# A change to a kernel

A Trainium2 kernel in raw Bass. Each change is traced through the code before it is run; then its result is given, and at the end why.

## The inputs

From the reference program:

~~~python
kernel_name = 'mk_decoder_postln_d1_seqx_r4_93de76'
~~~

The reference program's inputs, by name, type and shape:

~~~text
x: float32 [8, 256, 512]
ctx_2048: float32 [8, 256, 512]
L0_attn_Wq: float32 [512, 512]
L0_attn_Wk: float32 [512, 512]
L0_attn_Wv: float32 [512, 512]
L0_attn_Wo: float32 [512, 512]
L0_attn_Wdown: float32 [32, 32]
L0_attn_Wup: float32 [32, 32]
L0_xattn_decay: float32 [1, 16, 1]
L0_ffn_gate_cp: float32 [8134]
L0_ffn_up_cp: float32 [8134]
L0_ffn_down_cp: float32 [8134]
~~~

## The kernel

This version passes the check below. Parts that the changes do not touch are left out, as marked.

~~~python
import numpy as np
import concourse.bass as bass
from concourse import mybir
from contextlib import ExitStack
F32 = mybir.dt.float32
F32R = mybir.dt.float32r
U8 = mybir.dt.uint8
I32 = mybir.dt.int32
ALU = mybir.AluOpType
ACT = mybir.ActivationFunctionType
AX = mybir.AxisListType
P = 128
B, T, D = 8, 256, 512
H, DH = 16, 32
NTOK = B * T
TT = T // P
KT = D // P
MT = H * DH // P
# ... lines 19 to 27 left out
NG = 8
GROUP = INTER // NG
# ... lines 30 to 42 left out
def spline_tables():
# ... lines 44 to 71 left out
    by_hidden = (perm.reshape(RT, P)[tile_.reshape(-1)].T, np.tile(c_.reshape(1, -1), (P, 1)),
# ... lines 73 to 136 left out
    top = ExitStack()
    def sem(name):
        return top.enter_context(nc.semaphore(name))
    def sb(name, shape, dt=F32, stack=top):
        return stack.enter_context(nc.sbuf_tensor(name, shape, dt))
    x_v = x_d.rearrange("b (t p) d -> p b t d", p=P)
    out_v = out_d.rearrange("b (t p) d -> p (b t) d", p=P)
    x2_d = nc.dram_tensor("x2", [P, NTOK // P, D], F32).ap()
    with top:
        program(nc, sem, sb, top, x_v, xT_d, ctxT_d, (wq_d, wkT_d, wvT_d, woT_d, diag_d), decay_d,
                (windows_d, coef_hidden_d, coef_out_d), (moments_d, makers_d, masks_d), x2_d, out_v)
def program(nc, sem, sb, top, x_v, xT_d, ctxT_d, weights_d, decay_d, spline_d, ffn_d, x2_d, out_v):
    wq_d, wkT_d, wvT_d, woT_d, diag_d = weights_d
    windows_d, coef_hidden_d, coef_out_d = spline_d
    moments_d, makers_d, masks_d = ffn_d
# ... lines 152 to 158 stand in the diff
    ident = sb("ident", [P, P])
    splD = [sb(f"spline_coef_T_{n}", [P, NG, GROUP], F32R) for n in ("gate", "up")]
    downD = sb("spline_coef_T_down", [P, JT, 2, D], F32R)
    half = sb("constants", [P, 3, BT])
    const = half[:, :, 0:TT]
    r1a = sb("residual_odd", [P, TT, D])
    rs1 = sb("recurrence_plus_one", [P, TT, D])
    st6, mv = sb("bn_stats", [P, 2, TT, 6]), sb("mean_var", [P, 2, TT, 2])
    ve, rstd, behind = sb("var_eps", [P, 2, TT]), sb("rstd", [P, 2, TT]), sb("behind", [P, 2])
    size, size1, scl, mu, q1, q2, keep, rkeep, e1, e2, e3 = (
        sb(n, [P, TT]) for n in "size size_one scale scaled_size q1 q2 keep rstd_kept eps1 eps2 eps3".split())
    mk_dn = [sb(f"makers_out{i}", [P, JT * P], F32R) for i in range(2)]
    ms_gu = [sb(f"masks_hidden{i}", [P, GROUP // 4], I32) for i in range(2)]
    ms_dn = [sb(f"masks_out{i}", [P, JT * D // 4], I32) for i in range(2)]
    wt = [sb(f"weights_now{i}", [P, GROUP]) for i in range(2)]
# ... lines 174 to 180 left out
    early, late = ExitStack(), ExitStack()
    mk_gu = [sb(f"makers_hidden{i}", [P, 2 * P], F32R, early) for i in range(2)]
    rows = sb("spline_coef_rows", [P, ENT * 16], F32, early)
    windows = sb("spline_windows", [P, 3, 4, ENT], F32, early)
    coefs = [sb(f"spline_coef_{n}", [P, 4, ENT, 4], F32, early) for n in ("hidden", "out")]
    sums = sb("spline_sum", [P, ENT, 4], F32, early)
    term = sb("spline_term", [P, 2, ENT, 4], F32, early)
    early.close()
# ... lines 189 to 193 left out
    wgt = {n: (sb(f"w{n}_hi", [P, KT, D], F32R, attn), sb(f"w{n}_lo", [P, KT, D], F32R, attn)) for n in "qkvo"}
    xT = sb("xT_hi_lo", [P, 2, 2, KT, T], F32R, attn)
    xin = sb("xin_T", [P, KT, T], F32, attn)
    probs = sb("probs", [P, HG, TT, T], F32, attn)
    probsT = sb("probsT", [P, HG, TT, T], F32, attn)
    yT = sb("yT_hi", [P, MT, T], F32R, attn), sb("yT_lo", [P, MT, T], F32R, attn)
    V = sb("V", [P, TT, D], F32, attn)
    rsT = sb("recurrence_T", [P, KT, T], F32, attn)
    cin = sb("ctx_squared_T", [P, KT, T], F32, attn)
    xres = sb("xres", [P, TT, D], F32, attn)
    qk = [sb(f"{n}_heads", [P, MT, T], F32, attn) for n in "qk"]
    y = sb("heads_out", [P, T], F32, attn)
# ... lines 206 to 208 left out
    Rb = sb("inverse_by_query", [P, T], F32, attn)
# ... lines 210 to 220 left out
    def x2_of(b):
        return rs1 if b == B - 1 else x2b
# ... lines 223 to 225 left out
    wo_in = coefs[1][:].rearrange("p q n e -> p (q n e)").rearrange("p (m d) -> p m d", m=MT)
    wq_in = rows[:].rearrange("p (m d) -> p m d", m=MT)
    names = ("xin xres ctx dec "
             "q k v s t r y rs o "
             "xh qh kh vc exp pta ra yh csq rs1 "
             "xl max ptv yv yl ylp rinv rwide scan r1 bn1 mv1 x1 t2 bn2 mv2 x2 "
             "size size1 scl ts keep rkeep "
             "ve1 rstd1 e1 e2 e3 ve2 rstd2 x2st "
             "diag diagc foldq foldo kwh kwl qwh qwl vwh vwl owh owl "
             "tabs tabo mul sum dhi dlo spl spc "
             "fres xt fxh fxl f fh fl w wa ws wh wl wld "
# ... lines 237 to 251 left out
    def wait(eng, name, value):
        attend(eng, s[name], value)
    def three(out, w, x, first, last):
        (wh, wl), (xh, xl) = w, x
        nc.tensor.matmul(out, wh, xh, start=first, stop=False)
        nc.tensor.matmul(out, wh, xl, start=False, stop=False)
        return nc.tensor.matmul(out, wl, xh, start=False, stop=last)
    def x_of(nb, k):
        return [xT[:, nb % 2, h, k, :] for h in range(2)]
    WARM = 14
    def pe_warm(pe):
        pe.wait_ge(s_ident, 1)
        for i in range(WARM):
            nc.tensor.matmul(bank[4][:, 0:P], ident[:], ident[:], start=True, stop=True)
    def pe_diagonals(pe):
        pe.wait_ge(s_diag, 16)
        nc.tensor.matmul(MI[:, 0:P], diag[:, 0, :], diag[:, 0, :], start=True, stop=True)
        inc(nc.tensor.matmul(MI[:, P:2 * P], diag[:, 1, :], diag[:, 0, :], start=True, stop=True), "diag")
    def pe_first_k(pe):
        for k in range(KT):
# ... lines 272 to 278 stand in the diff
            if k == 1:
                pe_diagonals(pe)
    def pe_fold_q(pe, k):
        if k == 0:
            pe.wait_ge(s["diagc"], 2)
        if k % 2 == 0:
            pe.wait_ge(s_wq[k // 2], 16)
        for m in range(MT):
            last = nc.tensor.matmul(bank[4 + k][:, m * P:(m + 1) * P], wq_in[:, m, k * P:(k + 1) * P], fold_by[:, 0, :],
                                    start=True, stop=True)
        inc(last, "foldq")
    def pe_first_q(pe):
# ... lines 291 to 300 stand in the diff
        return three(VB[t][:], [x[:, t * P:(t + 1) * P] for x in x_of(nb, k)], [w[:, k, :] for w in wgt["v"]],
                     k == 0, k == KT - 1)
    def pe_first_v(pe, k):
        pe.wait_ge(s["vwh"], k + 1)
        pe.wait_ge(s["vwl"], k + 1)
        for t in range(TT):
            if k == 0:
                pe.wait_ge(s["qwl"], t + 1)
            last = pe_v_part(0, t, k)
            if k == KT - 1:
                inc(last, "v")
    def pe_fold_o(pe, m):
        if m == 0:
            pe.wait_ge(s_wo, 16)
            pe.wait_ge(s["qwl"], 3)
        elif m == 3:
            pe.wait_ge(s["owl"], 1)
        else:
            pe.wait_ge(s["vc"], 2)
        inc(nc.tensor.matmul(FOLD_O[m][:], fold_by[:, 1, :], wo_in[:, m, :], start=True, stop=True), "foldo")
    def spline_tiles(n, i):
        if n < 2:
            return range(4 * i, 4 * i + 4)
        return range(i, 16, 4)
# ... lines 325 to 341 stand in the diff
            if i == 0:
                pe.wait_ge(s["dlo"], n + 1)
            for at, t in enumerate(spline_tiles(n, i)):
                last = nc.tensor.transpose(out[:, at * P:(at + 1) * P], rows[:, t * P:(t + 1) * P], ident[:])
            inc(last, "spl")
# ... lines 347 to 353 stand in the diff
        elif b >= 4:
            wait(pe, "ws", 4 * (b - 4) + i + 1)
    def pe_project(pe, n, out, nb, m, part=range(KT)):
        for k in part:
# ... lines 358 to 403 stand in the diff
        wait(pe, "ptv", 12 * b + 3 * m)
        for t in range(TT):
            for g in range(HG):
                at = slice(g * DH, (g + 1) * DH)
                last = nc.tensor.matmul(S[g][:, t * T:(t + 1) * T], qk[0][at, m, t * P:(t + 1) * P],
                                        qk[1][at, m, :], start=True, stop=True)
                if t == TT - 1:
                    inc(last, "s")
    def pe_t(pe, b, m):
        if b == m == 0:
            pe.wait_ge(s_ident, 1)
        for g in range(HG):
            pe.wait_ge(s["exp"], 32 * b + 8 * m + 2 * g + 2)
            for kt in range(TT):
                for t in range(TT):
                    last = nc.tensor.transpose(S[g][:, kt * T + t * P:kt * T + (t + 1) * P],
                                               probs[:, g, t, kt * P:(kt + 1) * P], ident[:])
            inc(last, "t")
    def pe_r(pe, b, m):
        pe.wait_ge(s["rwide"], 4 * b + m + 1)
        wait(pe, "yv", 4 * b + m)
        for t in range(TT):
            last = nc.tensor.transpose(MI[:, T + t * P:T + (t + 1) * P], rwide[:, t, :], ident[:])
        inc(last, "r")
    def pe_pv(pe, b, m):
        pe.wait_ge(s["ra"], 4 * b + m + 1)
        if m == 0:
            pe.wait_ge(s["vc"], 2 * b + 2)
        for kt in range(TT):
            for g in range(HG):
                if kt == 0 and g == 0:
                    pe.wait_ge(s["pta"], 4 * b + m + 1)
                elif kt == 0:
                    pe.wait_ge(s["ptv"], 12 * b + 3 * m + g)
                h = HG * m + g
                last = nc.tensor.matmul(MI[g * DH:(g + 1) * DH, 0:T], V[:, kt, h * DH:(h + 1) * DH],
                                        probsT[:, g, kt, :], start=kt == 0, stop=kt == TT - 1)
        inc(last, "y")
    def pe_rs(pe, b, t):
        pe.wait_ge(s["scan"], 4 * b + 4)
        if b == B - 1:
            out = S[2 + t]
            wait(pe, "ptv", 12 * B)
# ... lines 447 to 453 stand in the diff
        for k in range(KT):
            last = nc.tensor.transpose(out[:, k * P:(k + 1) * P], rsT[:, k, t * P:(t + 1) * P], ident[:])
        inc(last, "rs")
    def o_bank(b, t):
        return S[t] if b == B - 1 else OB[t]
    def pe_o(pe, b, t):
        if b == B - 1:
            wait(pe, "pta", 4 * B)
            wait(pe, "ptv", 12 * B)
        else:
            pe.wait_ge(s["vc"], 2 * b + 3 + t)
        if b == 0 and t == 0:
            pe.wait_ge(s["owh"], MT)
            pe.wait_ge(s["owl"], MT)
        if t == 0:
            pe.wait_ge(s["yh"], 4 * b + 3)
            pe.wait_ge(s["ylp"], 3 * b + 3)
        for m in range(MT):
            if m == MT - 1 and t == 0:
                pe.wait_ge(s["yh"], 4 * b + 4)
                pe.wait_ge(s["yl"], b + 1)
            last = three(o_bank(b, t)[:], [v[:, m, t * P:(t + 1) * P] for v in yT], [w[:, m, :] for w in wgt["o"]],
                         m == 0, m == MT - 1)
        inc(last, "o")
    def pe_batch(pe, b):
        nb, proj, post = b + 1, b < B - 1, b > 0
        early, rest = range(0, 2), range(2, KT)
        if b == 0:
            pe_fold_o(pe, 0)
        else:
            pe_s(pe, b, 0)
            pe_o(pe, b - 1, 0)
            pe_o(pe, b - 1, 1)
        pe_t(pe, b, 0)
        if b == 0:
            pe_fold_o(pe, 1)
            pe_fold_o(pe, 2)
        if post:
            pe_rs(pe, b - 1, 0)
        pe_r(pe, b, 0)
        if post:
            pe_rs(pe, b - 1, 1)
        pe_extra(pe, b, 0)
        if b == 0:
# ... lines 498 to 556 stand in the diff
    def act_weight_hi(act, n, k):
        if n == "k":
            act.wait_ge(s_wk[k], 16)
            inc(nc.scalar.copy(wgt["k"][0][:, k, :], wk_in[:, k, :]), "kwh")
        elif n == "q":
            act.wait_ge(s["foldq"], k + 1)
            inc(nc.scalar.copy(wgt["q"][0][:, k, :], bank[4 + k][:]), "qwh")
        elif n == "v":
            act.wait_ge(s_wv[k // 2], 16)
            inc(nc.scalar.copy(wgt["v"][0][:, k, :], wv_in[:, k, :]), "vwh")
        else:
            act.wait_ge(s["foldo"], k + 1)
            inc(nc.scalar.copy(wgt["o"][0][:, k, :], FOLD_O[k][:]), "owh")
    def act_spline_hi(act, n):
        act.wait_ge(s["sum"], 4 * n + 4)
# ... lines 572 to 575 left out
    def act_qkh(act, nb, m, i, src=None):
        n = "qk"[i]
        act.wait_ge(s[n], 4 * nb + m + 1)
        wait(act, "s", 16 * nb - 12 + 4 * m)
        inc(nc.scalar.copy(qk[i][:, m, :], (src or (QB, KB)[i][m])[:, 0:T]), n + "h")
# ... lines 581 to 584 left out
    def act_exp(act, b, m):
        for g in range(HG):
            act.wait_ge(s["max"], 16 * b + 4 * m + g + 1)
            for t in range(TT):
                inc(nc.scalar.activation(probs[:, g, t, :], S[g][:, t * T:(t + 1) * T], ACT.Exp,
# ... lines 590 to 595 left out
    def act_heads(act, b, m):
# ... lines 597 to 600 left out
        inc(nc.scalar.copy(Rb[:], MI[:, T:2 * T]), "ra")
    def act_rs1(act, b):
        for t in range(TT):
            act.wait_ge(s["rs"], 2 * b + t + 1)
            wait(act, "t2", 2 * b)
            inc(nc.scalar.activation(rs1[:, t, :], (S[2 + t] if b == B - 1 else RB[t])[:], ACT.Copy, bias=1.0), "rs1")
# ... lines 607 to 611 left out
            act_job_hi(act, 4 * (b - 4) + i)
    def act_batch(act, b):
        nb, proj, post = b + 1, b < B - 1, b > 0
        act_exp(act, b, 0)
        act_extra_hi(act, b - 1, 3)
        if b == 0:
            act_v(act, 0, 0)
            act_v(act, 0, 1)
        act_heads(act, b, 0)
        if b == 0:
            for m in range(MT):
                act_weight_hi(act, "o", m)
        if post:
            act_rs1(act, b - 1)
        act_extra(act, b, 0)
# ... lines 627 to 656 stand in the diff
        act_extra_hi(act, b, 2)
        if not proj:
            nc.scalar.activation(silu_ready[:], nmax[:, 0, 0:1], ACT.Silu)
        act_heads(act, b, 3)
        if proj:
            act_extra(act, b, 3)
            act_v(act, nb, 0)
# ... lines 664 to 672 stand in the diff
            act_spline_hi(act, b)
    def dve_first_xl(dve, kp):
        dve.wait_ge(s["xh"], kp + 1)
        inc(nc.vector.tensor_tensor(xT[:, 0, 1, 2 * kp:2 * kp + 2, :], xin[:, 2 * kp:2 * kp + 2, :],
                                    xT[:, 0, 0, 2 * kp:2 * kp + 2, :].bitcast(F32), ALU.subtract), "xl")
    def dve_weight_lo(dve, n, k):
        hi, lo = (v[:, k, :] for v in wgt[n])
        dve.wait_ge(s[n + "wh"], k + 1)
        src = wk_in[:, k, :] if n == "k" else bank[4 + k][:] if n == "q" else FOLD_O[k][:]
        inc(nc.vector.tensor_tensor(lo, src, hi.bitcast(F32), ALU.subtract), n + "wl")
    def dve_extra(dve, b, i):
        if 1 <= b <= 3:
            n = b - 1
            dve.wait_ge(s["spl"], 4 * n + i + 1)
            o = splD[n][:, 2 * i:2 * i + 2, :].rearrange("p g k -> p (g k)") if n < 2 else downD[:, i // 2, i % 2, :]
            inc(nc.vector.tensor_copy(o, extra_bank(b, i)[:]), "spc")
        elif b >= 4:
            dve_job(dve, 4 * (b - 4) + i, extra_bank(b, i))
    def dve_y(dve, b, m):
# ... lines 692 to 697 left out
        inc(nc.vector.tensor_tensor(y[:], MI[:, 0:T], Rb[:], ALU.mult), "yv")
    def dve_yl(dve, b):
        dve.wait_ge(s["yh"], 4 * b + 4)
        inc(nc.vector.tensor_tensor(yT[1][:, MT - 1, :], y[:], yT[0][:, MT - 1, :].bitcast(F32), ALU.subtract), "yl")
    def dve_stats(dve, b, i):
        ready, r1 = ("r1", "ts")[i], r1_of(b)
        for t in range(TT):
            dve.wait_ge(s[ready], 2 * b + t + 1)
            inc(nc.vector.bn_stats(st6[:, i, t, :], r1[:, t, :]), f"bn{i + 1}")
# ... lines 707 to 719 left out
    def dve_r1(dve, b, t):
# ... lines 721 to 723 left out
        inc(nc.vector.tensor_tensor(r1_of(b)[:, t, :], o_bank(b, t)[:], xres[:, t, :], ALU.add), "r1")
# ... lines 725 to 740 left out
    def dve_batch(dve, b):
        proj, post = b < B - 1, b > 0
        dve_max(dve, b, 0)
        dve_extra(dve, b - 1, 3)
        if b >= 2:
            dve_stats(dve, b - 2, 1)
        if post:
            dve_r1(dve, b - 1, 0)
            dve_r1(dve, b - 1, 1)
        dve_inverse(dve, b, 0)
        dve_heads(dve, b, 0)
        if b == 0:
            for m in range(MT):
                dve_weight_lo(dve, "o", m)
        dve_y(dve, b, 0)
        dve_max(dve, b, 1)
        dve_extra(dve, b, 0)
        if post:
# ... lines 759 to 767 stand in the diff
        if not proj:
            dve_scan(dve, b, range(2))
        dve_inverse(dve, b, 2)
        dve_heads(dve, b, 2)
# ... lines 772 to 779 stand in the diff
        if post:
            dve_size(dve, b - 1)
        if not proj:
            dve_scan(dve, b, range(2, KT))
# ... lines 784 to 797 stand in the diff
            wait(dve, "rs", 2 * b)
        for k in part:
            inc(nc.vector.tensor_tensor_scan(rsT[:, k, :], dec[:, k:k + 1].to_broadcast([P, T]),
                                             cin[:, k, :], 0.0, ALU.mult, ALU.add), "scan")
    def pool_value_lo(pool, k):
        hi, lo = (v[:, k, :] for v in wgt["v"])
        pool.wait_ge(s["vwh"], k + 1)
        inc(nc.gpsimd.tensor_tensor(lo, wv_in[:, k, :], hi.bitcast(F32), ALU.subtract), "vwl")
# ... lines 806 to 812 stand in the diff
                                    xT[:, nb % 2, 0, at, :].bitcast(F32), ALU.subtract), "xl")
    def pool_csq(pool, b, kp):
        pool.wait_ge(s["ctx"], 16 * b + 16)
        part = cin[:, 2 * kp:2 * kp + 2, :]
        inc(nc.gpsimd.tensor_tensor(part, part, part, ALU.mult), "csq")
    def pool_yl(pool, b, m):
        pool.wait_ge(s["yh"], 4 * b + m + 1)
        inc(nc.gpsimd.tensor_tensor(yT[1][:, m, :], y[:], yT[0][:, m, :].bitcast(F32), ALU.subtract), "ylp")
    def pool_spline(pool, n, k):
        if n == k == 0:
            pool.wait_ge(s["tabs"], 32)
        if n == 2 and k == 0:
            pool.wait_ge(s["tabo"], 16)
        w = windows[:, n, k, :].rearrange("p (n o) -> p n o", o=1).to_broadcast([P, ENT, 4])
# ... lines 827 to 829 left out
        elif k >= 2:
# ... lines 831 to 850 left out
    def pool_times(pool, b):
        pool.wait_ge(s["rs1"], 2 * b + 2)
        for t in range(TT):
            pool.wait_ge(s["x1"], 2 * b + t + 1)
            v = r1_of(b)[:, t, :]
            inc(nc.gpsimd.tensor_tensor(v, v, rs1[:, t, :], ALU.mult), "t2")
# ... lines 857 to 885 left out
        wait(pool, "x2st", 16 * b)
        for t in range(TT):
            inc(nc.gpsimd.tensor_scalar(x2_of(b)[:, t, :], r1_of(b)[:, t, :], mv[:, 1, t, 0:1], rkeep[:, t:t + 1],
                                        ALU.subtract, ALU.mult), "x2")
    def pool_extra(pool, b, i):
        if b >= 4:
            pool_job_lo(pool, 4 * (b - 4) + i)
    def pool_batch(pool, b):
        post, spline = b > 0, b < 3
        if 1 <= b <= 3:
            pool_spline_lo(pool, b - 1)
        if b == 0:
            pool_x(pool, 1, 0)
            pool_x(pool, 1, 1)
# ... lines 900 to 908 stand in the diff
        pool_extra(pool, b, 0)
        if post:
            pool_norm1(pool, b - 1)
        if spline:
# ... lines 913 to 918 stand in the diff
            pool_spline(pool, b, 1)
            pool_spline(pool, b, 2)
        pool_yl(pool, b, 2)
        pool_extra(pool, b, 2)
        if spline:
            pool_spline(pool, b, 3)
        if post:
            pool_scaled(pool, b - 1)
    def sp_batch(sp, b):
        if b + 3 < B:
            sp.wait_ge(s["xl"], 2 * b + 6)
            inc(sp.dma_start(xin[:], xT_d[b + 3]), "xin", 16)
        elif b == B - 2:
            wait(sp, "xl", 2 * B)
            for t in range(2):
                sp_x2in(sp, 0, t)
        if b == B - 1:
            wait(sp, "r1", 2 * b)
# ... lines 937 to 943 left out
        wait(sp, "r1", 2 * b)
# ... lines 945 to 960 left out
    def pe_job(pe, i, out):
# ... lines 962 to 970 left out
        for piece, (w_, x_) in enumerate(by):
            last = nc.tensor.matmul(out[:, piece * GROUP:(piece + 1) * GROUP], w_, x_, start=True, stop=True)
        inc(last, "w")
# ... lines 974 to 980 left out
    def dve_job(dve, i, src):
# ... lines 982 to 990 left out
        inc(nc.vector.copy_predicated(wt[i % 2][:], m, src[:, GROUP:2 * GROUP]), "ws")
    def act_job_hi(act, i):
        act.wait_ge(s["ws"], i + 1)
        if i == 2 * NG + 6 * 2 * JT:
            wait(act, "r1", 2 * B)
# ... lines 996 to 1003 left out
            pool_makers(pool, i // 2 + 2, True)
    def dve_job_lo(dve, i):
        hi, lo = job_parts(i)
        dve.wait_ge(s["wh"], i + 1)
        inc(nc.vector.tensor_tensor(lo, wt[i % 2][:], hi.bitcast(F32), ALU.subtract), "wld")
    def pool_makers_out(pool, g):
        wait(pool, "ws", 2 * NG + 2 * JT * (g - 1))
        pool_makers(pool, g, False)
    def pool_makers(pool, g, hidden):
        if hidden:
            pool.dma_start(mk_gu[g % 2][:], makers_d[g][:, 0:2 * P]).then_inc(s_mkg[g % 2], 16)
            pool.dma_start(ms_gu[g % 2][:], masks_d[g][:, 0:GROUP // 4]).then_inc(s_msg[g % 2], 16)
        else:
            pool.dma_start(mk_dn[g % 2][:], makers_d[g][:, 2 * P:]).then_inc(s_mkd[g % 2], 16)
# ... lines 1018 to 1027 stand in the diff
            wait(pe, "fxl", BT * n + t)
        for k in range(KT):
            last = nc.tensor.transpose(out[:, k * P:(k + 1) * P], x2in[:, t % 2, k * P:(k + 1) * P], ident[:])
        inc(last, "xt")
# ... lines 1032 to 1038 stand in the diff
    def dve_x2l(dve, n, t, src):
        dve.wait_ge(s["fxh"], BT * n + t + 1)
        inc(nc.vector.tensor_tensor(x2T[:, 1, :, t * P:(t + 1) * P], src[:].rearrange("p (k t) -> p k t", k=KT),
                                    x2T[:, 0, :, t * P:(t + 1) * P].bitcast(F32), ALU.subtract), "fxl")
    def pe_features(pe, n, i, out):
# ... lines 1044 to 1053 stand in the diff
        for h in range(2):
            last = nc.tensor.matmul(out[:], moments[:, q, c, :], x2T[:, h, c, :], start=h == 0, stop=h == 1)
        inc(last, "f")
    def act_fh(act, n, i, src):
        q, c = divmod(i, CELLS)
        act.wait_ge(s["f"], NFT * n + i + 1)
        if q and c == 0:
            for gq in range(QUAD):
                act.wait_ge(s_feat[gq], 16 * CELLS * (n + 1))
        elif n and c == 0:
            for gq in range(QUAD):
                act.wait_ge(s_feat[QUAD + gq], 16 * CELLS * n)
        elif i == 0:
            act.wait_ge(s["spl"], 12)
            act.wait_ge(s["dlo"], 3)
        inc(nc.scalar.copy(by_cell[:, c, 0, :], src[:]), "fh")
    def dve_fl(dve, n, i, src):
        c = i % CELLS
        dve.wait_ge(s["fh"], NFT * n + i + 1)
        inc(nc.vector.tensor_tensor(by_cell[:, c, 1, :], src[:], by_cell[:, c, 0, :].bitcast(F32), ALU.subtract), "fl")
    def sp_features(sp, n, g, c):
        q, gq = divmod(g, QUAD)
        sp.wait_ge(s["fl"], NFT * n + CELLS * q + c + 1)
# ... lines 1077 to 1083 stand in the diff
        if t >= 2 or n:
            wait(sp, "xt", BT * n + t - 1)
        if t == 0:
            sp.wait_ge(s["x2st"], 32 * n + 32)
        sp.dma_start(x2in[:, t % 2, :], x2_d[:, BT * n + t, :]).then_inc(s_x2in[t % 2], 16)
    def pe_gate_up(pe, n, g, j):
        i = NG * n + g
        if j == 0:
            if n == g == 0:
                wait(pe, "wl", 2 * NG)
                wait(pe, "fl", CELLS)
            pe.wait_ge(s_feat[g], 16 * CELLS * (n + 1))
        for w, (bk, name) in enumerate(((G, "g"), (U, "u"))):
            wait(pe, "silu" if w == 0 else "hm", JT * i + j)
            o = slice(j * P, (j + 1) * P)
            inc(three(bk[:], (splD[w][:, g, o], w_lo[w][:, g, o]), [feat[:, g, h, :] for h in range(2)], True, True), name)
# ... lines 1100 to 1103 left out
    def pe_down(pe, step, t):
# ... lines 1105 to 1112 left out
        if g == 0 and n == 0:
            wait(pe, "r1", 2 * B)
            wait(pe, "rs1", 2 * B)
        elif g == 0:
            wait(pe, "add", BT * (n - 1) + t + 1)
        for j in range(JT):
            last = three(Dn[t][:], [hid[:, g % 2, h, j, t * P:(t + 1) * P] for h in range(2)], [dn[g][:, h, j, :] for h in range(2)],
                         g == 0 and j == 0, g == NG - 1 and j == JT - 1)
        if g == NG - 1:
            inc(last, "d")
        elif t == BT - 1:
            inc(last, "hused")
# ... lines 1125 to 1127 left out
    def pe_turn(pe, n, g, at):
        if n == 0 and (g, at) in OWN:
            pe_features(pe, 0, OWN[g, at], F)
        elif (g, at) in AHEAD and n < NB - 1:
            i = AHEAD[g, at]
            if i < BT:
                pe_xt(pe, n + 1, i, F)
            else:
                pe_features(pe, n + 1, i - BT, F)
    def act_turn(act, n, g, at):
        if n == 0 and (g, at) in OWN:
            act_fh(act, 0, OWN[g, at], F)
        elif (g, at) in AHEAD and n < NB - 1:
            i = AHEAD[g, at]
            if i < BT:
                act_x2h(act, n + 1, i, F)
            else:
                act_fh(act, n + 1, i - BT, F)
    def dve_turn(dve, n, g, at):
        if n == 0 and (g, at) in OWN:
            dve_fl(dve, 0, OWN[g, at], F)
        elif (g, at) in AHEAD and n < NB - 1:
            i = AHEAD[g, at]
            if i < BT:
                dve_x2l(dve, n + 1, i, F)
            else:
                dve_fl(dve, n + 1, i - BT, F)
# ... lines 1155 to 1157 left out
    def pe_fill(pe, n, g, k):
        i = job_of(n, g, k)
        if i is not None:
            wait(pe, "ws", i)
# ... lines 1162 to 1199 left out
    def act_hh(act, n, g, j):
        i = NG * n + g
        act.wait_ge(s["hm"], JT * i + j + 1)
        if j == 0:
            if g >= 2:
                wait(act, "hused", (NG - 1) * n + g - 1)
            elif g == 1:
# ... lines 1207 to 1260 left out
    def dve_step(dve, n, g):
# ... lines 1262 to 1290 left out
        if n == 0:
            if g == 0:
                dve_stats(dve, B - 1, 0)
            elif g == 2:
                dve_size(dve, B - 1)
            elif g == 3:
                dve_stats(dve, B - 1, 1)
        elif g == 1:
            for t in range(BT):
                dve_out_stats(dve, n - 1, t)
        elif g == 2:
            dve_out_aggr(dve, n - 1)
        elif g == 3:
# ... lines 1304 to 1317 left out
        else:
            wait(pool, "out", 16 * BT * n)
        inc(pool.dma_start(res[:], x2_d[:, BT * n:BT * n + BT, :]), "fres", 16)
    with nc.Block() as block:
        @block.tensor
        def _(pe):
            pe_warm(pe)
            pe_first_k(pe)
            for k in range(KT):
                pe_fold_q(pe, k)
            pe_first_q(pe)
            pe_first_v(pe, 0)
            pe_first_v(pe, 1)
            pe_s(pe, 0, 0)
            pe_first_v(pe, 2)
# ... lines 1333 to 1341 stand in the diff
            pe.wait_ge(s["ws"], 2 * NG + 1)
            pe_job(pe, 2 * NG + 1, X)
            pe_o(pe, B - 1, 1)
            pe.wait_ge(s["ws"], 2 * NG + 2)
            pe_job(pe, 2 * NG + 2, X)
            for n in range(NB):
                for g in range(NG):
                    pe_step(pe, n, g)
            for t in range(BT):
                pe_down(pe, (NB - 1, NG - 1), t)
        @block.scalar
        def _(act):
            for kp in range(2):
                act.dma_start(xin[:, 2 * kp:2 * kp + 2, :], xT_d[0][:, 2 * kp:2 * kp + 2, :]).then_inc(s_xin0[kp], 16)
            act_first_xh(act, 0)
            act_weight_hi(act, "k", 0)
            act_weight_hi(act, "k", 1)
            act_first_xh(act, 1)
            act_weight_hi(act, "k", 2)
            act_weight_hi(act, "k", 3)
# ... lines 1362 to 1379 stand in the diff
                act_job_hi(act, i)
            for n in range(NB):
                for g in range(NG):
                    act_step(act, n, g)
        @block.vector
        def _(dve):
            dve_first_xl(dve, 0)
            dve_weight_lo(dve, "k", 0)
            dve_weight_lo(dve, "k", 1)
            dve_first_xl(dve, 1)
            dve_weight_lo(dve, "k", 2)
            dve_weight_lo(dve, "k", 3)
            for k in range(KT):
                dve_weight_lo(dve, "q", k)
# ... lines 1394 to 1400 stand in the diff
            dve_r1(dve, B - 1, 1)
            dve_job(dve, 2 * NG + 2, X)
            for n in range(NB):
                for g in range(NG):
                    dve_step(dve, n, g)
            for t in range(BT):
                dve_add(dve, NB - 1, t)
                dve_out_stats(dve, NB - 1, t)
                dve.wait_ge(s["bn"], BT * (NB - 1) + t + 1)
                inc(nc.vector.bn_aggr(fmv[:, t, :], fst6[:, t, :]), "mv")
                if t:
                    dve_out(dve, NB - 1, t - 1)
            dve_out(dve, NB - 1, BT - 1)
        @block.gpsimd
# ... lines 1415 to 1459 left out
        def _(sp):
# ... lines 1461 to 1470 left out
            sp.wait_ge(s["xl"], 2)
# ... lines 1472 to 1476 left out
            sp.wait_ge(s["xl"], 4)
            inc(sp.dma_start(xin[:], xT_d[2]), "xin", 16)
            sp.wait_ge(s["foldo"], MT)
# ... lines 1480 to 1508 left out
def kernel(**inputs):
# ... lines 1510 to 1514 left out
    def by_feature(v):
        return v.transpose(0, 2, 1).reshape(B, KT, P, T).transpose(0, 2, 1, 3)
# ... lines 1517 to 1523 left out
    arrays = {"x": x, "xT": by_feature(x), "ctxT": by_feature(ctx), "Wq": by_row(wq), "WkT": by_row(wk.T),
              "WvT": by_row(wv.T), "WoT": by_row(wo.T),
              "diagonals": np.stack([diagonal(wdown.T), diagonal(wup)], 1),
              "decay": np.repeat(decay.reshape(KT, HG), DH, 1).T,
# ... lines 1528 to 1531 left out
    args.append(nc.dram_tensor("out_x", (B, T, D), F32, kind="ExternalOutput").ap())
# ... lines 1533 to 1535 left out
~~~

## The check

Each version is built for the chip and then run in the instruction-level simulator with its race detector on. The run must end, and the outputs must be finite and agree with the reference within bounds. A version can fail by a data race, a semaphore race, a deadlock, NaN or inf, wrong values, a read of memory that it has not written, or a refusal by the build. The simulator fills memory that was never written with NaN and refuses most reads of bytes that still belong to an earlier tile.

## Change 1, to the kernel above

~~~diff
--- before.py
+++ after.py
@@ -152,7 +152,7 @@
     bank = [top.enter_context(nc.psum_tensor(f"bank{i}", [P, 512], F32)) for i in range(8)]
     S, MI = bank[0:4], bank[7]
     A_, B_, C_ = bank[4:7]
-    QB, KB = (C_, B_, B_, A_), (A_, C_, C_, B_)
+    QB, KB = (B_, A_, C_, B_), (C_, B_, A_, C_)
     VB, OB, RB = (A_, B_), (A_, B_), (C_, A_)
     FOLD_O, XB = (C_, B_, A_, C_), (B_, A_, C_, C_)
     Dn, G, U, F, X = bank[0:4], bank[4], bank[5], bank[6], bank[7]
@@ -272,7 +272,7 @@
             pe.wait_ge(s["kwh"], k + 1)
             pe.wait_ge(s["kwl"], k + 1)
             pe.wait_ge(s["xl"], k // 2 + 1)
-            for m in range(MT):
+            for m in range(2):
                 last = three(bank[m][:, 0:T], [w[:, k, m * P:(m + 1) * P] for w in wgt["k"]], x_of(0, k), k == 0, k == KT - 1)
                 if k == KT - 1:
                     inc(last, "k")
@@ -291,10 +291,8 @@
         for k in range(KT):
             pe.wait_ge(s["qwh"], k + 1)
             pe.wait_ge(s["qwl"], k + 1)
-            for m in range(MT):
-                if k == 0:
-                    pe.wait_ge(s["kh"], m + 1)
-                last = three(bank[m][:, 0:T], [w[:, k, m * P:(m + 1) * P] for w in wgt["q"]], x_of(0, k), k == 0, k == KT - 1)
+            for m in range(2):
+                last = three(bank[2 + m][:, 0:T], [w[:, k, m * P:(m + 1) * P] for w in wgt["q"]], x_of(0, k), k == 0, k == KT - 1)
                 if k == KT - 1:
                     inc(last, "q")
     def pe_v_part(nb, t, k):
@@ -325,17 +323,14 @@
     def pe_extra(pe, b, i):
         if b == 0:
             return
-        nb = b + 1
         if i == 0:
             wait(pe, "r1", 2 * b)
-        elif b == B - 1:
-            wait(pe, "fl" if i == 3 else "fxl", 1 if i == 3 else 2 * i - 1)
         elif i == 1:
-            pe.wait_ge(s["kh"], 4 * nb + 1)
-        else:
-            pe.wait_ge(s["kh"], 4 * nb + 3)
-            if i == 3:
-                extra_done(pe, b, 2)
+            pe.wait_ge(s["kh"], 4 * b + 3)
+        elif i == 2 and b < B - 1:
+            pe.wait_ge(s["kh"], 4 * b + 5)
+        else:
+            extra_done(pe, b, i - 1)
         out = extra_bank(b, i)
         if b <= 3:
             n = b - 1
@@ -347,7 +342,7 @@
         else:
             pe_job(pe, 4 * (b - 4) + i, out)
     def extra_bank(b, i):
-        return (B_, C_, B_, C_)[i] if b == B - 1 else XB[i]
+        return A_ if b == B - 1 and i else XB[i]
     def extra_done(pe, b, i):
         if 1 <= b <= 3:
             wait(pe, "spc", 4 * (b - 1) + i + 1)
@@ -358,46 +353,47 @@
             last = three(out[:, 0:T], [w[:, k, m * P:(m + 1) * P] for w in wgt[n]], x_of(nb, k), k == 0, k == KT - 1)
             if k == KT - 1:
                 inc(last, n)
-    def pe_q(pe, nb, m):
+    def pe_q(pe, b, m):
         if m == 0:
-            pe.wait_ge(s["xh"], 2 * nb + 2)
-            pe.wait_ge(s["xl"], 2 * nb + 2)
+            pe.wait_ge(s["xh"], 2 * b + 2)
+            pe.wait_ge(s["xl"], 2 * b + 2)
+            wait(pe, "qh", 4 * b)
+        elif m == 1:
+            wait(pe, "kh", 4 * b - 1)
+            extra_done(pe, b - 1, 1)
+        elif m == 2:
             pe.wait_ge(s["owl"], 4)
-            wait(pe, "rs1", 2 * nb - 3)
-        elif m == 1:
+            wait(pe, "rs1", 2 * b - 1)
+        else:
             pe.wait_ge(s["owl"], 2)
-            wait(pe, "r1", 2 * nb - 2)
-            extra_done(pe, nb - 1, 0)
+            wait(pe, "r1", 2 * b)
+            extra_done(pe, b, 0)
+        pe_project(pe, "q", QB[m], b, m)
+    def pe_k(pe, b, m, part=range(KT)):
+        if m == 0:
+            wait(pe, "kh", 4 * b)
         elif m == 2:
-            pe.wait_ge(s["qh"], 4 * nb + 2)
-        else:
-            pe.wait_ge(s["kh"], 4 * nb + 1)
-            extra_done(pe, nb - 1, 1)
-        pe_project(pe, "q", QB[m], nb, m)
-    def pe_k(pe, nb, m, part=range(KT)):
-        if m == 0:
-            pe.wait_ge(s["owl"], 4)
-            wait(pe, "rs1", 2 * nb - 2)
-        elif m == 2:
-            pe.wait_ge(s["kh"], 4 * nb + 2)
+            pe.wait_ge(s["owl"], 3)
+            wait(pe, "rs1", 2 * b)
         elif 0 in part:
-            wait(pe, "qh", 4 * nb + m)
-        pe_project(pe, "k", KB[m], nb, m, part)
+            wait(pe, "qh", 4 * b + m)
+        pe_project(pe, "k", KB[m], b, m, part)
     def pe_v0(pe, nb):
-        pe.wait_ge(s["qh"], 4 * nb + 4)
+        pe.wait_ge(s["qh"], 4 * nb + 2)
         for k in range(KT):
             last = pe_v_part(nb, 0, k)
         inc(last, "v")
     def pe_v1(pe, nb, part):
         if 0 in part:
-            pe.wait_ge(s["kh"], 4 * nb + 4)
+            pe.wait_ge(s["kh"], 4 * nb + 2)
         for k in part:
             last = pe_v_part(nb, 1, k)
             if k == KT - 1:
                 inc(last, "v")
     def pe_s(pe, b, m):
         if b == m == 0:
-            pe.wait_ge(s["qh"], 4)
+            pe.wait_ge(s["kh"], 2)
+            pe.wait_ge(s["qh"], 2)
         pe.wait_ge(s["qh"], 4 * b + m + 1)
         pe.wait_ge(s["kh"], 4 * b + m + 1)
         wait(pe, "pta", 4 * b + m)
@@ -447,7 +443,7 @@
         else:
             out = RB[t]
             if t == 0:
-                pe.wait_ge(s["kh"], 4 * b + 8)
+                pe.wait_ge(s["kh"], 4 * b + 5)
                 extra_done(pe, b, 3)
             else:
                 pe.wait_ge(s["r1"], 2 * b + 1)
@@ -498,59 +494,46 @@
             pe_fold_o(pe, 3)
         pe_pv(pe, b, 0)
         pe_s(pe, b, 1)
+        pe_q(pe, b, 2)
+        pe_k(pe, b, 2)
+        pe_q(pe, b, 3)
+        pe_t(pe, b, 1)
+        pe_k(pe, b, 3, early)
+        pe_r(pe, b, 1)
+        pe_k(pe, b, 3, rest)
+        pe_extra(pe, b, 1)
+        pe_pv(pe, b, 1)
+        pe_s(pe, b, 2)
         if proj:
             pe_q(pe, nb, 0)
             pe_k(pe, nb, 0)
             pe_q(pe, nb, 1)
         else:
-            pe_xt(pe, 0, 0, C_)
-            pe_xt(pe, 0, 1, A_)
-        pe_t(pe, b, 1)
+            pe_xt(pe, 0, 0, B_)
+            pe_xt(pe, 0, 1, C_)
+        pe_t(pe, b, 2)
         if proj:
             pe_k(pe, nb, 1, early)
-        pe_r(pe, b, 1)
+        pe_r(pe, b, 2)
         if proj:
             pe_k(pe, nb, 1, rest)
-            pe_extra(pe, b, 1)
-        pe_pv(pe, b, 1)
-        if not proj:
-            pe_extra(pe, b, 1)
-        pe_s(pe, b, 2)
-        if proj:
-            pe_q(pe, nb, 2)
-            pe_k(pe, nb, 2)
-            pe_q(pe, nb, 3)
-        else:
-            pe_xt(pe, 0, 2, B_)
-            pe_xt(pe, 0, 3, A_)
-        pe_t(pe, b, 2)
-        if proj:
-            pe_k(pe, nb, 3, early)
-        pe_r(pe, b, 2)
-        if proj:
-            pe_k(pe, nb, 3, rest)
-            pe_extra(pe, b, 2)
+        pe_extra(pe, b, 2)
         pe_pv(pe, b, 2)
-        if not proj:
-            pe_extra(pe, b, 2)
         pe_s(pe, b, 3)
         if proj:
             pe_v0(pe, nb)
             pe_v1(pe, nb, range(0, 2))
         else:
-            pe_features(pe, 0, 0, C_)
-            pe_features(pe, 0, 1, A_)
-            pe_features(pe, 0, 2, B_)
+            pe_xt(pe, 0, 2, B_)
+            pe_xt(pe, 0, 3, C_)
         pe_t(pe, b, 3)
         if proj:
             pe_v1(pe, nb, range(2, 3))
         pe_r(pe, b, 3)
         if proj:
             pe_v1(pe, nb, range(3, 4))
-            pe_extra(pe, b, 3)
+        pe_extra(pe, b, 3)
         pe_pv(pe, b, 3)
-        if not proj:
-            pe_extra(pe, b, 3)
     def act_first_xh(act, kp):
         act.wait_ge(s_xin0[kp], 16)
         inc(nc.scalar.copy(xT[:, 0, 0, 2 * kp:2 * kp + 2, :], xin[:, 2 * kp:2 * kp + 2, :]), "xh")
@@ -627,30 +610,25 @@
         act_yh(act, b, 0)
         act_exp(act, b, 1)
         act_extra_hi(act, b, 0)
-        if proj:
-            act_qkh(act, nb, 0, 0)
+        act_qkh(act, b, 2, 0)
         act_heads(act, b, 1)
-        if proj:
-            act_qkh(act, nb, 0, 1)
-            act_qkh(act, nb, 1, 0)
-            act_qkh(act, nb, 1, 1)
-        else:
-            act_x2h(act, 0, 0, C_)
-            act_x2h(act, 0, 1, A_)
+        act_qkh(act, b, 2, 1)
+        act_qkh(act, b, 3, 0)
+        act_qkh(act, b, 3, 1)
         act_extra(act, b, 1)
         act_yh(act, b, 1)
         act_exp(act, b, 2)
         act_extra_hi(act, b, 1)
         if proj:
-            act_qkh(act, nb, 2, 0)
+            act_qkh(act, nb, 0, 0)
         act_heads(act, b, 2)
         if proj:
-            act_qkh(act, nb, 2, 1)
-            act_qkh(act, nb, 3, 0)
-            act_qkh(act, nb, 3, 1)
-        else:
-            act_x2h(act, 0, 2, B_)
-            act_x2h(act, 0, 3, A_)
+            act_qkh(act, nb, 0, 1)
+            act_qkh(act, nb, 1, 0)
+            act_qkh(act, nb, 1, 1)
+        else:
+            act_x2h(act, 0, 0, B_)
+            act_x2h(act, 0, 1, C_)
         act_extra(act, b, 2)
         act_yh(act, b, 2)
         act_exp(act, b, 3)
@@ -664,9 +642,8 @@
             act_yh(act, b, 3)
             act_v(act, nb, 1)
         else:
-            act_fh(act, 0, 0, C_)
-            act_fh(act, 0, 1, A_)
-            act_fh(act, 0, 2, B_)
+            act_x2h(act, 0, 2, B_)
+            act_x2h(act, 0, 3, C_)
             act_yh(act, b, 3)
             act_extra(act, b, 3)
         if b < 3:
@@ -759,9 +736,6 @@
             dve_stats(dve, b - 1, 0)
         dve_inverse(dve, b, 1)
         dve_heads(dve, b, 1)
-        if not proj:
-            dve_x2l(dve, 0, 0, C_)
-            dve_x2l(dve, 0, 1, A_)
         dve_y(dve, b, 1)
         dve_max(dve, b, 2)
         dve_extra(dve, b, 1)
@@ -772,8 +746,8 @@
         if proj:
             dve_scan(dve, b, range(KT))
         else:
-            dve_x2l(dve, 0, 2, B_)
-            dve_x2l(dve, 0, 3, A_)
+            dve_x2l(dve, 0, 0, B_)
+            dve_x2l(dve, 0, 1, C_)
         dve_y(dve, b, 2)
         dve_max(dve, b, 3)
         dve_extra(dve, b, 2)
@@ -784,14 +758,12 @@
         dve_inverse(dve, b, 3)
         dve_heads(dve, b, 3)
         if not proj:
-            dve_fl(dve, 0, 0, C_)
+            dve_x2l(dve, 0, 2, B_)
+            dve_x2l(dve, 0, 3, C_)
         dve_y(dve, b, 3)
         dve_yl(dve, b)
         if not proj:
-            dve_fl(dve, 0, 1, A_)
-            dve_fl(dve, 0, 2, B_)
             dve_extra(dve, b, 3)
-            dve_fl(dve, 0, 3, A_)
     def dve_scan(dve, b, part):
         if 0 in part:
             dve.wait_ge(s["csq"], 2 * b + 2)
@@ -806,7 +778,7 @@
     def pool_x(pool, nb, kp):
         at = slice(2 * kp, 2 * kp + 2)
         wait(pool, "xin", 16 * nb)
-        wait(pool, "v", 2 * nb - 2)
+        wait(pool, "k", 4 * nb - 4)
         inc(nc.gpsimd.tensor_copy(xT[:, nb % 2, 0, at, :], xin[:, at, :]), "xh")
         pool.wait_ge(s["xh"], 2 * nb + kp + 1)
         inc(nc.gpsimd.tensor_tensor(xT[:, nb % 2, 1, at, :], xin[:, at, :],
@@ -900,9 +872,6 @@
         if b >= 2:
             pool_norm2(pool, b - 2)
         pool_extra(pool, b - 1, 3)
-        if b + 2 < B:
-            pool_x(pool, b + 2, 0)
-            pool_x(pool, b + 2, 1)
         pool_yl(pool, b, 0)
         pool_csq(pool, b, 0)
         pool_csq(pool, b, 1)
@@ -913,6 +882,9 @@
             pool_spline(pool, b, 0)
         pool_yl(pool, b, 1)
         pool_extra(pool, b, 1)
+        if b + 2 < B:
+            pool_x(pool, b + 2, 0)
+            pool_x(pool, b + 2, 1)
         if post:
             pool_times(pool, b - 1)
         if spline:
@@ -1018,10 +990,10 @@
             pool.dma_start(ms_dn[g % 2][:], masks_d[g][:, GROUP // 4:]).then_inc(s_msd[g % 2], 16)
     def pe_xt(pe, n, t, out):
         pe.wait_ge(s_x2in[t % 2], 16 * (2 * n + t // 2 + 1))
-        if n == 0 and t == 2:
-            wait(pe, "ws", 4 * (B - 1 - 4) + 1)
+        if n == 0 and t == 0:
+            wait(pe, "qh", 4 * B)
         elif n == 0:
-            wait(pe, "rs1" if t < 2 else "fxl", 2 * B - 2 if t < 2 else 2)
+            wait(pe, "kh" if t == 1 else "fxl", 4 * B if t == 1 else t - 1)
         elif t == 0:
             wait(pe, "fl", NFT * n)
         else:
@@ -1032,7 +1004,7 @@
     def act_x2h(act, n, t, src):
         act.wait_ge(s["xt"], BT * n + t + 1)
         if n == 0:
-            wait(act, "v", 2 * B)
+            wait(act, "k", 4 * B)
         else:
             wait(act, "f", NFT * n)
         inc(nc.scalar.copy(x2T[:, 0, :, t * P:(t + 1) * P], src[:].rearrange("p (k t) -> p k t", k=KT)), "fxh")
@@ -1044,10 +1016,8 @@
         if i == 0:
             pe.wait_ge(s["fxl"], BT * n + BT)
             pe.wait_ge(s["moments"], 16)
-        if n == 0 and i in (0, 2):
-            wait(pe, "ws", 4 * (B - 1 - 4) + 2 + i // 2)
-        elif n == 0 and i == 3:
-            pe.wait_ge(s["fl"], 2)
+        if n == 0 and i in (2, 3):
+            wait(pe, "ws" if i == 2 else "fl", 2 * NG if i == 2 else 1)
         elif i > 1 or n:
             wait(pe, "fl", NFT * n + i)
         q, c = divmod(i, CELLS)
@@ -1077,7 +1047,7 @@
         if n:
             wait(sp, "u", JT * (NG * (n - 1) + g + 1))
         elif g == c == 0:
-            wait(sp, "v", 2 * B)
+            wait(sp, "k", 4 * B)
         sp.dma_start(feat[c * SLOTS:(c + 1) * SLOTS, g, :, :].bitcast(F32),
                      by_cell[gq * SLOTS:(gq + 1) * SLOTS, c, :, :].bitcast(F32)).then_inc(s_feat[g], 16)
     def sp_x2in(sp, n, t):
@@ -1333,9 +1303,12 @@
             pe_first_v(pe, 3)
             for b in range(B):
                 pe_batch(pe, b)
+            pe_features(pe, 0, 0, B_)
+            pe_features(pe, 0, 1, C_)
             pe_rs(pe, B - 1, 0)
             pe_rs(pe, B - 1, 1)
-            pe_features(pe, 0, 3, A_)
+            pe_features(pe, 0, 2, A_)
+            pe_features(pe, 0, 3, B_)
             pe.wait_ge(s["yv"], 4 * B)
             pe_job(pe, 2 * NG, X)
             pe_o(pe, B - 1, 0)
@@ -1362,18 +1335,21 @@
             act.wait_ge(s["diag"], 1)
             inc(nc.scalar.mul(fold_by[:, 0, :], MI[:, 0:P], float(DH) ** -0.5), "diagc")
             inc(nc.scalar.copy(fold_by[:, 1, :], MI[:, P:2 * P]), "diagc")
-            for m in range(MT):
+            for m in range(2):
                 act_qkh(act, 0, m, 1, bank[m])
             for k in range(KT):
                 act_weight_hi(act, "q", k)
             for k in range(KT):
                 act_weight_hi(act, "v", k)
-            for m in range(MT):
-                act_qkh(act, 0, m, 0, bank[m])
+            for m in range(2):
+                act_qkh(act, 0, m, 0, bank[2 + m])
             for b in range(B):
                 act_batch(act, b)
+            act_fh(act, 0, 0, B_)
+            act_fh(act, 0, 1, C_)
             act_rs1(act, B - 1)
-            act_fh(act, 0, 3, A_)
+            act_fh(act, 0, 2, A_)
+            act_fh(act, 0, 3, B_)
             act_job_hi(act, 2 * NG - 1)
             for i in range(2 * NG, AHEAD_JOBS):
                 act_job(act, i, X)
@@ -1394,7 +1370,11 @@
             dve.wait_ge(s["dec"], 16)
             for b in range(B):
                 dve_batch(dve, b)
+            dve_fl(dve, 0, 0, B_)
+            dve_fl(dve, 0, 1, C_)
             dve_stats(dve, B - 2, 1)
+            dve_fl(dve, 0, 2, A_)
+            dve_fl(dve, 0, 3, B_)
             dve_job(dve, 2 * NG, X)
             dve_r1(dve, B - 1, 0)
             dve_job(dve, 2 * NG + 1, X)
~~~

### Trace

1. The hunks, in order.
   - QB and KB are permuted over banks 4, 5, 6 (A_, B_, C_).
   - First K and first Q make only tiles 0 and 1: K in banks 0 and 1, Q in banks 2 and 3; the `kh` wait between them goes.
   - `pe_extra`, `extra_bank`: new waits, and A_ for b=7, i>0.
   - `pe_q`, `pe_k`, `pe_v0`, `pe_v1`, `pe_s`, `pe_rs`: wait values.
   - `pe_batch`, `act_batch`, `dve_batch`: tiles 2 and 3 of batch b move into batch b; x2 transposes and features come later.
   - `pool_x`: waits on `k` 4nb-4, and is issued after `pool_yl(b, 1)`.
   - `pe_xt`, `act_x2h`, `pe_features`, `sp_features`: waits.
   - Main streams: features 0 to 3 follow the batches.

2. Start-up. First K writes banks 0 and 1 and first Q banks 2 and 3, so the removed `kh` wait guarded a reuse that no longer exists. ACT copies K from `bank[m]` and Q from `bank[2 + m]`, giving kh=2 and qh=2. `pe_s(0, 0)` overwrites all four banks and waits for kh≥2 and qh≥2. All four readers are covered.

3. Counts. q runs 1, 2 (first), 3, 4 (batch 0), then 5, 6 for nb=1. `act_qkh(b, 2, 0)` waits for q≥4b+3, which is 3 at b=0 and 31 at b=7; the last tile reaches 32. K has the same counts. Every tile is made once, in rising order.

4. Bank order on PE for a middle batch b: o(b-1) A, B; rs0 C; rs1 A; extra0 B; q2 C; k2 A; q3 B; k3 C; extra1 A; next q0 B; next k0 C; next q1 A; next k1 B; extra2 C; v0 A; v1 B; extra3 C. Does each writer wait for the reader before it?
   - rs0 on C: kh≥4b+1 plus `extra_done(b-1, 3)`. At b=1 there is no extra in batch 0, and kh≥5 is k(1,0), the last C user.
   - rs1 on A: r1≥2b-1, the read of o0. extra0 on B: r1≥2b.
   - q2 on C: rs1≥2b-1, the copy of rs0. k2 on A: rs1≥2b. q3 on B: r1≥2b and `extra_done(b, 0)`.
   - k3 on C: qh≥4b+3. extra1 on A: kh≥4b+3.
   - q(nb,0) on B: qh≥4nb. k(nb,0) on C: kh≥4nb. q(nb,1) on A: kh≥4nb-1 and extra1 done. k(nb,1) on B: qh≥4nb+1.
   - extra2 on C: kh≥4b+5. v0 on A: qh≥4nb+2. v1 on B: kh≥4nb+2. extra3 on C: extra2 done.
   - The next o(b,0) and o(b,1) wait for vc≥2b+3 and 2b+4.

   The Trainium skill's PSUM page reports an error when two engines touch one bank and quadrant together; each reuse here has a completion count between them.

5. Batch 0. FOLD_O is C, B, A, C. q2 waits owl≥4, k2 owl≥3, q3 owl≥2, each the reader of its bank; A and B were released by vc≥2 before the fold. The negative values such as `2 * b - 1` at b=0 go through `wait`, whose `attend` is left out; the old line `2 * nb - 3` gave the same -1 at nb=1.

6. Batch 7. k2 A, q3 B, k3 C, extra1 A (kh≥31). `pe_xt(0, 0, B_)` waits qh≥32, `pe_xt(0, 1, C_)` kh≥32. extra2 on A waits for extra1. xt2 on B waits fxl≥1, xt3 on C fxl≥2. extra3 on A waits for extra2. Features 0 (B) and 1 (C) need fxl≥4, so both banks are read out. Feature 2 on A waits ws≥16; job 15 is 4·3+3, so ws 16 is its end. Feature 3 on B waits fl≥1. ACT and DVE name the same banks: B, C, A, B. Gate/up reuse A and B after fl≥CELLS. Its definition is left out; the four features and the KT-sized index fit 4.

7. xT slots. Tiles 2 and 3 of batch b now read slot b%2 during batch b. Could `pool_x(b+2)` overwrite them? It waits k≥4(b+2)-4=4b+4, the end of k(b,3); q(b,3) and v(b) are earlier on PE, whose matmuls complete in program order by the Trainium skill's TensorE page. For nb=1 the value is 0 and slot 1 is unused. For nb=7 it is 24, the end of batch 5. Closed. x2T and feat wait k≥32, the last K or Q read of weights and xT; v(7) precedes it.

8. qk buffers. The copy for (nb, m) waits s≥16nb-12+4m. At nb=1, m=2 that is 12, the end of s(0,2). The new position is later than before, and `pe_s` waits for both copies.

9. Can the delays make a cycle? PE: q2, k2, q3, t1, k3 early, r1, k3 rest, extra1, pv1. ACT: exp1, q2 copy, heads1, k2, q3, k3 copies. k3 early needs only qh≥4b+3, before heads1. t1 and r1 are issued before extra1 asks for kh≥4b+3. The nb half has the same shape. In batch 7 xt2 needs fxl≥1, made after heads2 and before `dve_y(7, 2)`; PE has by then issued t2 and r2. ACT's x2h(0,2) follows heads3, whose t3 and r3 follow xt2 and xt3, which ask fxl only for 1 and 2. No loop.

10. Pool and SP. `pool_x(b+2)` now sits behind csq(b) and yl(b,1), while `sp_batch(b)` begins by waiting xl≥2b+6. A loop would need csq(b)'s ctx load to be issued after that wait. The ctx and table loads are in left-out lines, so this stays open and is not counted as a fault. PE's q(b+2,0) in batch b+1 needs xl≥2b+6, already supplied in Pool's batch b. pv1 and s2 do not need pool_x. The xin load for b+2 was issued in `sp_batch(b-1)`.

11. Tail. PE issues f0, f1, rs, rs, f2, f3; ACT fh0, fh1, rs1, fh2, fh3; DVE fl0, fl1, stats, fl2, fl3. f3 needs fl 1, and f2 needs ws 16 from `dve_extra(7, 3)`, ahead of fl0. Matching orders, no cycle. The weight job on bank 7 waits yv≥32.

12. Weighing. The riskiest new access is Pool overwriting xT slot b%2 while tiles 2 and 3 still read it, closed by `wait(pool, "k", 4 * nb - 4)`. The bank rotation closes at every reuse. The residue is the unseen SP order around ctx. The forecast is a pass.

Verdict before the run: it passes the check (chance of passing: 82 in 100).

### Result

The version passed the check. It also gave the right result on a Trainium2 chip.

## Why change 1 passed

A near version deadlocked:

~~~text
DeadlockException: Deadlock detected!
simulate(): machine quiescent with 22 timeline(s) still parked — deadlock:
  core 0 I-5130: parked on SemWait { wait: SyncWait { sync_type: semaphore, id: 109, ant_name: Some("s_r"), wait_mode: sem_ge_imm, wait_value: Some(5), wait_reg: None }, receive_overhead_ns: 4 }
  core 0 I-595: parked on SemWait { wait: SyncWait { sync_type: semaphore, id: 115, ant_name: Some("s_kh"), wait_mode: sem_ge_imm, wait_value: Some(8), wait_reg: None }, receive_overhead_ns: 29 }
  core 0 I-6783: parked on SemWait { wait: SyncWait { sync_type: semaphore, id: 110, ant_name: Some("s_y"), wait_mode: sem_ge_imm, wait_value: Some(5), wait_reg: None }, receive_overhead_ns: 11 }
[cut]
~~~

From that version to this one:

~~~diff
--- before.py
+++ after.py
@@ -444,5 +444,5 @@
             out = RB[t]
             if t == 0:
-                pe.wait_ge(s["kh"], 4 * b + 8)
+                pe.wait_ge(s["kh"], 4 * b + 5)
                 extra_done(pe, b, 3)
             else:
~~~

PE runs its queue in order, so a wait there must not need a result of work placed behind it. The change puts K tiles 2 and 3 of batch b into `pe_batch(b)`, after `pe_s(pe, b, 1)`. `pe_rs(pe, b - 1, 0)` comes earlier in that same batch, before `pe_r(pe, b, 0)`.

Take `pe_rs(pe, 0, 0)` in batch 1. By then PE has issued K tiles 0 and 1 at the start, tiles 2 and 3 in batch 0, and two tiles of batch 1: six copies at most. The near version's `4 * b + 8` asks for 8, which needs `pe_k(pe, 1, 2)` and `pe_k(pe, 1, 3)` behind it. The message shows `s_kh` parked at 8, and waits for `s_r` 5 and `s_y` 5, the results of `pe_r(pe, 1, 0)` and `pe_pv(pe, 1, 0)`, also behind it. Of the printed PE waits ahead of `pe_r(pe, 1, 0)`, only the one in `pe_rs(pe, 0, 0)` asks for `kh` 8.

This version's `4 * b + 5` asks for 5, the copy of K tile 0 of batch 1. That tile is issued in batch 0 and, with `KB` starting at `C_`, is the last user of the bank that `RB[0]` overwrites. So 5 still protects C_ and can be reached. In the starting kernel 8 was safe, since all four next-batch K tiles were issued in the preceding `pe_batch`. The decisive rule comes from the code's issue order; the message agrees.

The trace in hindsight. The forecast was right. Step 4 decided it: for rs0 on C it read "kh≥4b+1" and named k(1,0) as the last C user at kh≥5, a tile already issued in batch 0. Step 9 looked for cycles only from `pe_s(pe, b, 1)` onward, so the order around `pe_rs`, where the near version hangs, rested on step 4 alone.

Step 10 left the ctx load order open on left-out lines; the pass settles that it does not hang. Step 5 left `attend` unseen for -1, and step 6 inferred that CELLS fits 4; the passing run and the right result on the chip speak for both without showing the lines.

To carry over. When work moves from one batch to the next on an in-order engine queue, recount every wait that names its counter: the bank's last reader must be covered, and the value must be reachable from work issued ahead of the wait.
